# A change to a kernel

A Trainium2 kernel in raw Bass. Each change is traced through the code before it is run; then its result is given, and at the end why.

## The inputs

From the reference program:

~~~python
kernel_name = 'mk_perceiver_d1_seqx_r2_522e7c'
~~~

The reference program's inputs, by name, type and shape:

~~~text
x: float32 [1, 256, 512]
ctx_1024: float32 [1, 25088, 512]
L0_xattn_Wq: float32 [512, 512]
L0_xattn_Wk: float32 [512, 512]
L0_xattn_Wv: float32 [512, 512]
L0_xattn_gq: float32 [32]
L0_xattn_bq: float32 [32]
L0_xattn_gk: float32 [32]
L0_xattn_bk: float32 [32]
L0_xattn_Wp: float32 [512, 512]
L0_xattn_bp: float32 [512]
L0_attn_qkv_w: float32 [512, 1536]
L0_attn_qkv_b: float32 [1536]
L0_attn_out_w: float32 [512, 512]
L0_attn_out_b: float32 [512]
L0_ffn_ln_g: float32 [512]
L0_ffn_ln_b: float32 [512]
L0_ffn_router_w: float32 [512, 8]
L0_ffn_up_W: float32 [8, 512, 2048]
L0_ffn_up_b: float32 [8, 2048]
L0_ffn_down_W: float32 [8, 2048, 512]
L0_ffn_down_b: float32 [8, 512]
L0_ffn_spec0_W: float32 [2, 2048, 2048]
L0_ffn_spec0_b: float32 [2, 2048]
L0_ffn_ln0_g: float32 [2, 2048]
L0_ffn_ln0_b: float32 [2, 2048]
L0_ffn_spec1a_W: float32 [2, 2048, 1024]
L0_ffn_spec1a_b: float32 [2, 1024]
L0_ffn_spec1b_W: float32 [2, 1024, 2048]
L0_ffn_spec1b_b: float32 [2, 2048]
L0_ffn_ln1_g: float32 [2, 2048]
L0_ffn_ln1_b: float32 [2, 2048]
L0_ffn_spec2_W: float32 [2, 2048, 2048]
L0_ffn_spec2_b: float32 [2, 2048]
~~~

## The kernel

This version passes the check below. Parts that the changes do not touch are left out, as marked.

~~~python
from contextlib import ExitStack
import concourse.bass as bass
from concourse import mybir
TOK, C, H, D = 256, 512, 16, 32
NK = 25088
P = 128
TT, CT = TOK // P, C // P
KT = NK // P
HG = P // D
DR = D - 1
CR = H * DR
# ... lines 12 to 18 stand in the diff
RAW = 2
LAYERS = [
    ("up0", "gelu", 4, "xn", "h1", 0),
# ... lines 22 to 33 left out
OUT_TILES = {"up0": 16, "up1": 16, "up2": 16, "up3": 16, "spec0": 16, "spec1a": 8, "spec1b": 16,
# ... lines 35 to 37 left out
NORM_OUT = {"spec0": "h2", "spec1b": "h1"}
# ... lines 39 to 52 left out
CHUNKS = {n: layer_chunks(n, kt) for n, _, kt, *_ in LAYERS}
# ... lines 54 to 68 left out
COLS, BIAS_COLS = {}, 0
# ... lines 70 to 73 left out
BIAS = {"up0": ("up_b", 0), "up1": ("up_b", 1), "up2": ("up_b", 2), "up3": ("up_b", 3),
        "spec0": ("spec0_b", 0), "spec1a": ("spec1a_b", 0), "spec1b": ("spec1b_b", 0),
        "spec2": ("spec2_b", 0)}
# ... lines 77 to 83 stand in the diff
            return scope.enter_context(nc.sbuf_tensor(name, shape, dt))
        def ps(name, shape, scope):
            return scope.enter_context(nc.psum_tensor(name, shape, f32))
        def sem(name):
            return life.enter_context(nc.semaphore(name))
        named = {}
        def once(name):
            if name not in named:
                named[name] = sem(name)
            return named[name]
# ... lines 94 to 97 left out
        basis = sb("basis", [P, HG * DR], f32, setup)
        head_vecs = sb("head_vecs", [P, 4, D], f32, setup)
        x_t = sb("x_t", [P, CT, TOK], f32, setup)
# ... lines 101 to 107 stand in the diff
        w_hi, w_lo = [], []
        for i in range(WR):
            if i == WR // 2:
                late_slots = ExitStack()
                qkv_w = sb("qkv_w", [P, CT, 3 * C], f32, late_slots)
                wp = sb("wp", [P, CT, C], f32, late_slots)
# ... lines 114 to 120 stand in the diff
        neg_half = sb("neg_half", [P, 1])
        stat = sb("stat", [P, 4, 32])
        row_stat = sb("row_stat", [P, TT, 6])
# ... lines 124 to 126 left out
        router_w = sb("router_w", [P, CT, E])
        early = ExitStack()
        rows = sb("bias_rows", [P, 5, C], f32, early)
# ... lines 130 to 136 stand in the diff
        wk_lo = sb("wk_lo", [P, CT, CR], f32r, attn)
        wv_hi = sb("wv_hi", [P, CT, C], f32r, attn)
        wv_lo = sb("wv_lo", [P, CT, C], f32r, attn)
        q_hi = sb("q_hi", [P, NG, TOK], f32r, attn)
        q_lo = sb("q_lo", [P, NG, TOK], f32r, attn)
        k_c = sb("k_centred", [P, H, DR], f32, attn)
        k_sq = sb("k_sq", [P, H, DR], f32, attn)
# ... lines 144 to 158 stand in the diff
        qkv = sb("qkv", [P, TT, 3 * C], f32, mid)
        qk_t = sb("qk_t", [P, 2, NG, TOK], f32, mid)
        first_scores = sb("first_scores", [P, HG, NG, P], f32, mid)
        later_scores = sb("later_scores", [P, HG, NG, P], f32, mid)
        mid_t = sb("mid_t", [P, CT, TOK], f32, mid)
# ... lines 164 to 170 stand in the diff
        early.close()
        psum_m = ExitStack()
        mid_ps = ps("mid_ps", [P, 8, 512], psum_m)
        psum_m.close()
        cross_bank, x1_bank, key_sum_bank = (2, 3), ((4, 5), (6, 7)), (4, 5)
# ... lines 176 to 186 left out
        hid["xn"] = (sb("xn_hi", [P, CT, TOK], f32r, ffn), sb("xn_lo", [P, CT, TOK], f32r, ffn))
# ... lines 188 to 199 left out
        ffn.close()
        def as_rows(t):
# ... lines 202 to 209 stand in the diff
        k_kept = sem("k_kept")
        k_var_made, k_dev_made = sem("k_var_made"), sem("k_dev_made")
        k_normed = sem("k_normed")
        k_blocked = sem("k_blocked")
# ... lines 214 to 220 stand in the diff
        f_made = sem("f_made")
        f_read = sem("f_read")
        h_made = sem("h_made")
        pre_added, mean_made = sem("pre_added"), sem("mean_made")
        mean_copied, centred = sem("mean_copied"), sem("centred")
        sq_made, sq_added, var_made = sem("sq_made"), sem("sq_added"), sem("var_made")
        root_step, scaled = sem("root_step"), sem("scaled")
        applied = sem("applied")
        y_made, y_read = sem("y_made"), sem("y_read")
        done = sem("done")
# ... lines 231 to 245 stand in the diff
        def one(t, i):
            return t[:, i] if isinstance(i, int) else t[:, bass.ds(i, 1)].rearrange("p o t -> p (o t)")
# ... lines 248 to 258 left out
        def spread_tiles(name, q, i):
            if name not in APPLY_IN:
                return ()
            per = FT // CHUNKS[name]
# ... lines 263 to 270 left out
        @block.sync
        def _(sp):
# ... lines 273 to 287 stand in the diff
            sp.wait_ge(once("q_parts_made"), 1)
# ... lines 289 to 295 stand in the diff
            def get_keys(it, r):
# ... lines 297 to 310 stand in the diff
                    sp.dma_start(w_raw[i][:], a["w"][bass.ds(it * RAW + i, 1)]
                                 .rearrange("o p n -> (o p) n")).then_inc(w_in[i], 16)
            for i in range(TT):
                sp.wait_ge(y_read, 2 + TT * HALVES * len(DOWNS) - TT + i + 1)
                sp.dma_start(out[:, i], x[:, i]).then_inc(done, 16)
            sp.wait_ge(done, 16 * TT)
        @block.gpsimd
        def _(pool):
            g = nc.gpsimd
            own, count = sem("pool_own"), [0]
            def link(ins):
                count[0] += 1
                ins.then_inc(own, 1)
                pool.wait_ge(own, count[0])
# ... lines 325 to 339 left out
            link(g.affine_select(out=c3, in_=c3, compare_op=ALU.not_equal, fill=float(D) ** -0.5,
                                 base=-DR, pattern=[[-D, HG], [0, DR]], channel_multiplier=1))
# ... lines 342 to 360 stand in the diff
                if not last:
                    low_part(it, r + 1)
                deviation(it, r)
            low_part(0, 0)
# ... lines 365 to 383 stand in the diff
            g.memset(ones[:], 1.0).then_inc(once("mid_consts"), 1)
            def half_deviations(tag, first, n):
# ... lines 386 to 392 left out
            g.tensor_tensor(x[:], x[:], repeat(rows[:, 1], TT), ALU.add).then_inc(once("x1_offset"), 1)
# ... lines 394 to 398 left out
                .then_inc(once("router_consts"), 1)
            half_deviations("x2", 4, 2)
# ... lines 401 to 437 stand in the diff
                s.activation(w_hi[i][:], w_raw[i % RAW][:], ACT.Copy).then_inc(w_hi_made, 1)
            high(0, 0, 0, 0)
            high(0, 0, 0, 1)
            for i in range(TT):
                act.wait_ge(once("x1n_turned"), i + 1)
                s.activation(mid_t[:, 2:4, i * P:(i + 1) * P],
                             mid_ps[:, x1_bank[i][1], 0:2 * P].rearrange("p (c t) -> p c t", c=2),
                             ACT.Copy).then_inc(once("x1_t_high"), 1)
            def exponential(i, which):
                act.wait_ge(once("qk_min_made"), 2 * i + (1 if which == K else 2))
                part = qk_min[:, i, which * C:(which + 1) * C]
                s.activation(part, part, ACT.Exp).then_inc(once("qk_exp"), 1)
            def copy_turned(i, which):
                act.wait_ge(once("qk_turned"), 2 * i + (1 if which == K else 2))
                s.activation(qk_t[:, which, :, i * P:(i + 1) * P],
                             mid_ps[:, turned_bank[i, which]].rearrange("p (g t) -> p g t", g=NG),
                             ACT.Copy).then_inc(once("qk_t_made"), 1)
# ... lines 455 to 464 left out
            s.activation(mid_t[:, :, 0:P], mid_ps[:, first_values_bank].rearrange("p (c t) -> p c t", c=CT),
                         ACT.Copy).then_inc(once("first_values_t"), 1)
            act.wait_ge(once("old_scores"), 1)
            for h in (3, 2, 0, 1):
                s.activation(first_scores[:, h], mid_ps[:, old_bank[h]].rearrange("p (g t) -> p g t", g=NG),
                             ACT.Copy).then_inc(once("old_copied"), 1)
            for j in range(2):
                act.wait_ge(once("later_values"), j + 1)
                s.activation(mid_t[:, 2 * j:2 * j + 2, P:TOK],
                             mid_ps[:, later_values_bank[j], 0:TOK].rearrange("p (c t) -> p c t", c=2),
                             ACT.Copy).then_inc(once("later_values_t"), 1)
            high(0, 0, 0, 3)
            act.sem_inc(f_read, 4)
            act.wait_ge(once("bias_cols_in"), 16)
            def column(key, half, q, per_q, more):
                first, per = COLS[key]
# ... lines 481 to 505 left out
            for half in range(HALVES):
                for name, kind, kt, src, dst, e in LAYERS:
                    per = OUT_TILES[name] // CHUNKS[name]
# ... lines 509 to 513 left out
                    for q in quads(act, name, kt):
                        for i in range(4):
                            for n in spread_tiles(name, q, i):
                                apply(half, APPLY_IN[name], n)
                            for j in range(per):
                                n = i * per + j
                                slot = n % 4
# ... lines 521 to 535 left out
                                else:
                                    if name in APPLY_IN:
                                        act.wait_ge(applied, half * (2 * FT) + (q * (4 * per) + n + 1))
# ... lines 539 to 542 left out
                            step, norm = hook(name, q, i)
# ... lines 544 to 546 left out
        def _(dve):
            v = nc.vector
            own, count = sem("dve_own"), [0]
            def link(ins):
                count[0] += 1
                ins.then_inc(own, 1)
                dve.wait_ge(own, count[0])
# ... lines 554 to 570 left out
            def layernorm(dst, src, cen, sqr, eps, tag, meanwhile):
# ... lines 572 to 575 left out
                dve.sem_inc(once(tag + "_read"), 1)
# ... lines 577 to 579 left out
                    .then_inc(once(tag + "_var"), 1)
                meanwhile()
# ... lines 582 to 631 stand in the diff
            dve.wait_ge(once("wv_in"), 16)
            link(v.tensor_copy(wv_hi[:], wv[:]))
# ... lines 634 to 640 stand in the diff
                link(v.tensor_copy(wk_hi[:, c], wk_ps))
                link(v.tensor_tensor(wk_lo[:, c], wk_ps, wk_hi[:, c].bitcast(f32), ALU.subtract))
            dve.sem_inc(once("wk_split"), 1)
# ... lines 644 to 663 left out
            v.tensor_copy(tmp[:, :, D - 1], stat[:, 0, 0:TT * H]).then_inc(once("q_rows_made"), 1)
            dve.wait_ge(once("q_turned"), 1)
            link(v.tensor_copy(q_hi[:], q_turned_in))
            v.tensor_tensor(q_lo[:], q_turned_in, q_hi[:].bitcast(f32), ALU.subtract)\
# ... lines 668 to 687 stand in the diff
                link(v.tensor_tensor(x[:, i], x[:, i], mid_ps[:, cross_bank[i]], ALU.add))
                link(v.bn_stats(row_stat[:, i], x[:, i]))
# ... lines 690 to 705 left out
            def feature(i, which):
                n = 3 * i + (1 if which == K else 2)
                part = slice(which * C, (which + 1) * C)
# ... lines 709 to 804 left out
            def low_tile(half, q, per_q, name, dst, n):
                dve.wait_ge(f_read, at(half, TILES_HALF, q, per_q, FILL_BASE[name] + n + 1 + 4))
                hi, lo = (one(t, q * per_q + n) for t in hid[dst])
# ... lines 808 to 810 left out
            def low_applied(half, norm, n):
                dve.wait_ge(applied, half * (2 * FT) + FT * NORMS.index(norm) + n + 1)
                hi, lo = (t[:, n] for t in hid[NORM_OUT[norm]])
# ... lines 814 to 816 left out
            def normalisation(half, step, norm):
                k0 = NORMS.index(norm) if norm else 0
                var, root, scratch = moment[:, 1], moment[:, 2], moment[:, 3]
                if step == "mean":
# ... lines 821 to 823 left out
                    for k in range(4):
                        part = pre[:, 4 * k:4 * k + 4]
# ... lines 826 to 853 left out
                if step == "scale":
                    for k in range(4):
                        part = pre[:, 4 * k:4 * k + 4]
# ... lines 857 to 864 left out
            def add_expert(half, name, e, i):
# ... lines 866 to 871 left out
                v.scalar_tensor_tensor(x[:, i], y_ps[:, i], rt[:, 5, i, (E // 2) * half + e:(E // 2) * half + e + 1],
                                       x[:, i], ALU.mult, ALU.add).then_inc(y_read, 1)
            def router_step(name, q, i):
                if (name, q, i) == ("spec1b", 0, 0):
                    dve.wait_ge(once("gates_turned"), 1)
                    v.tensor_copy(gate_t[:], m_ps[0:E, 0, TOK:2 * TOK]).then_inc(once("gate_t_made"), 1)
                if (name, q, i) == ("spec1b", 1, 0):
                    dve.wait_ge(once("x_with_rows"), 1)
                    for t in range(TT):
                        dve.wait_ge(y_made, t + 1)
                        v.tensor_tensor(x[:, t], x[:, t], y_ps[:, t], ALU.add).then_inc(y_read, 1)
            for half in range(HALVES):
                for name, kind, kt, src, dst, e in LAYERS:
                    per = OUT_TILES[name] // CHUNKS[name]
# ... lines 886 to 910 left out
        def _(pe):
            t = nc.tensor
            def turn_rows(dst, src_rows, made, turned):
                for i in range(TT):
                    pe.wait_ge(once(made), i + 1)
                    for c in range(CT):
                        ins = t.transpose(dst(c, i), src_rows[:, i, c * P:(c + 1) * P], ident[:])
                    ins.then_inc(once(turned), 1)
            pe.wait_ge(once("consts"), 1)
            pe.wait_ge(once("wk_in"), 16)
            for c in range(CT):
                for b in range(CT):
# ... lines 923 to 929 stand in the diff
                for c in range(CT):
                    ins = t.matmul(kv_ps[:, i], x_t[:, c, i * P:(i + 1) * P], wq[:, c],
                                   start=(c == 0), stop=(c == CT - 1))
            ins.then_inc(once("q_made"), 1)
            def project(it, r, which, c, n):
                hi, lo = ((wk_hi, wk_lo), (wv_hi, wv_lo))[which]
                left, right = ((ctx_hi, hi), (ctx_lo, hi), (ctx_hi, lo))[n]
                n_out = (CR, C)[which]
                ins = t.matmul(kv_ps[:, which, 0:n_out], left[r % 2][:, c], right[:, c],
# ... lines 939 to 994 stand in the diff
                    ins = t.transpose(q_turned_in[:, grp, i * P:(i + 1) * P],
                                      big[1][:, i, grp * P:(grp + 1) * P], ident[:])
# ... lines 997 to 1027 stand in the diff
            turn_rows(lambda c, i: mid_ps[:, x1_bank[i][c // 2], c % 2 * P:(c % 2 + 1) * P], xn, "x1n_made",
                      "x1n_turned")
            def piece(i, which):
# ... lines 1031 to 1049 left out
            def lin_scores(banks, keys, queries, made):
                for grp in range(NG):
                    for h in range(HG):
                        own = slice(D * h, D * h + D)
# ... lines 1054 to 1057 left out
            def lin_values(dst, grp, keys, scores, start, stop):
                for h in range(HG):
                    first = 2 * C + P * grp + D * h
# ... lines 1061 to 1073 left out
            pe.sem_inc(w_used, 2)
# ... lines 1075 to 1142 left out
            for half in range(HALVES):
                for name, kind, kt, src, dst, e in LAYERS:
                    s_hi, s_lo = hid[src]
                    per = OUT_TILES[name] // CHUNKS[name]
# ... lines 1147 to 1152 left out
                    for q in quads(pe, name, kt):
                        for i in range(4):
                            pe.wait_ge(w_lo_made, at(half, CHUNKS_HALF, q, 4, CHUNK_BASE[name] + i + 1))
                            if kind == "down":
                                hi, lo = (w[i][:].rearrange("p (f n) -> p f n", f=4) for w in (w_hi, w_lo))
# ... lines 1158 to 1170 left out
                            for j in range(per):
                                n = i * per + j
                                slot = n % 4
# ... lines 1174 to 1208 left out
    for half in range(HALVES):
# ... lines 1210 to 1245 left out
~~~

## The check

Each version is built for the chip and then run in the instruction-level simulator with its race detector on. The run must end, and the outputs must be finite and agree with the reference within bounds. A version can fail by a data race, a semaphore race, a deadlock, NaN or inf, wrong values, a read of memory that it has not written, or a refusal by the build. The simulator fills memory that was never written with NaN and refuses most reads of bytes that still belong to an earlier tile. The race detector takes semaphore waits and drains, with what follows from them, as order. Queue order serves between TensorE's matmuls and transposes, except in the row-tile case below; on another engine it does not order a compute instruction's write after an earlier compute instruction's read, whatever the distance. It also counts as data races, when nothing orders them, two engines on one PSUM bank and 32-partition quadrant, reads included; two matmuls from different row tiles of one tiling mode into one bank and quadrant; and two Pool instructions in which different Q7 cores both read or both write the same 16 partitions, the cores being counted from each operand's start partition. A wait on an engine's compute instruction covers its earlier compute instructions. Most reads of SBUF or PSUM bytes last written under another tensor's name are refused, padding included.

## Change 1, to the kernel above

~~~diff
--- before.py
+++ after.py
@@ -12,7 +12,7 @@
 NG = H // HG
 F, E, HALVES = 2048, 8, 2
 FT = F // P
-UNROLL = 4
+UNIT = 3
 Q, K, V = 0, 1, 2
 CHUNK = 2048
 WR = 4
@@ -77,7 +77,7 @@
 def perceiver_block(nc, a, out, NKT=KT):
     f32, f32r = mybir.dt.float32, mybir.dt.float32r
     ALU, ACT, AX = mybir.AluOpType, mybir.ActivationFunctionType, mybir.AxisListType.X
-    nq = (NKT - 4) // UNROLL
+    last_unit = (NKT - 1) // UNIT
     life = ExitStack()
     with life:
         def sb(name, shape, dt=f32, scope=life):
@@ -101,7 +101,7 @@
         big = [sb(f"setup_big{i}", [P, TT, C], f32, setup) for i in range(2)]
         setup.close()
         first_slots = ExitStack()
-        early_probs = [sb(f"even_probs{i}", [P, HG, 2, TOK], f32, first_slots) for i in range(2)]
+        probs = [sb(f"probs{i}", [P, 6, 2, TOK], f32, first_slots) for i in range(2)]
         k_blocks = [sb(f"k_blocks{i}", [P, HG, C // HG], f32, first_slots) for i in range(2)]
         k_rows = [sb(f"k_rows{i}", [P, HG, C // HG], f32, first_slots) for i in range(2)]
         first_slots.close()
@@ -114,7 +114,13 @@
                 late_slots.close()
             w_hi.append(sb(f"w_hi{i}", [P, CHUNK], f32r))
             w_lo.append(sb(f"w_lo{i}", [P, CHUNK], f32r))
-        w_raw = [sb(f"w_raw{i}", [P, CHUNK]) for i in range(RAW)]
+        w_raw = [sb("w_raw0", [P, CHUNK])]
+        lent = ExitStack()
+        kt_hi, kt_lo = [sb("kt_hi2", [P, NG, P], f32r, lent)], [sb("kt_lo2", [P, NG, P], f32r, lent)]
+        v_sb = [sb(f"v_sb{i}", [P, C], f32, lent) for i in (4, 5)]
+        lent.close()
+        w_raw.append(sb("w_raw1", [P, CHUNK]))
+        o_sum = sb("o_sum", [P, NG, TOK])
         x = sb("x_rows", [P, TT, C])
         xn = sb("x_norm", [P, TT, C])
         ident = sb("ident", [P, P])
@@ -130,7 +136,7 @@
         out_w = sb("out_w", [P, CT, C], f32, early)
         lnv = sb("ln_rows", [P, 2, C], f32, early)
         attn = ExitStack()
-        raw = [sb(f"ctx_raw{i}", [P, CT, P], f32, attn) for i in range(4)]
+        raw = [sb(f"ctx_raw{i}", [P, CT, P], f32, attn) for i in range(3)]
         ctx_hi = [sb(f"ctx_hi{i}", [P, CT, P], f32r, attn) for i in range(2)]
         ctx_lo = [sb(f"ctx_lo{i}", [P, CT, P], f32r, attn) for i in range(2)]
         wk_hi = sb("wk_hi", [P, CT, CR], f32r, attn)
@@ -144,15 +150,13 @@
         k_var = sb("k_var", [P, 3, H], f32, attn)
         k_eps = sb("k_eps", [P, 1], f32, attn)
         k_n = sb("k_n", [P, H, D], f32, attn)
-        kt_hi = [sb(f"kt_hi{i}", [P, NG, P], f32r, attn) for i in range(2)]
-        kt_lo = [sb(f"kt_lo{i}", [P, NG, P], f32r, attn) for i in range(2)]
-        v_sb = [sb(f"v_sb{i}", [P, C], f32, attn) for i in range(4)]
-        probs = [early_probs, [sb(f"odd_probs{i}", [P, HG, 2, TOK], f32, attn) for i in range(2)]]
-        zeros = probs[1][1][:, 0].rearrange("p j t -> p (j t)")
+        kt_hi = [sb(f"kt_hi{i}", [P, NG, P], f32r, attn) for i in range(2)] + kt_hi
+        kt_lo = [sb(f"kt_lo{i}", [P, NG, P], f32r, attn) for i in range(2)] + kt_lo
+        v_sb = [sb(f"v_sb{i}", [P, C], f32, attn) for i in range(4)] + v_sb
+        probs += [sb(f"probs{i}", [P, 6, 2, TOK], f32, attn) for i in (2, 3)]
         psum_a = ExitStack()
-        o_ps = ps("o_ps", [P, NG, TOK], psum_a)
         kv_ps = ps("kv_ps", [P, 2, C], psum_a)
-        s_ps = ps("s_ps", [P, HG, 2, TOK], psum_a)
+        s_ps = ps("s_ps", [P, 6, 2, TOK], psum_a)
         psum_a.close()
         attn.close()
         mid = ExitStack()
@@ -164,7 +168,6 @@
         causal = sb("causal", [P, P], f32, mid)
         ones = sb("ones", [P, P], f32, mid)
         norm = sb("norm", [P, TT, H], f32, mid)
-        o_t = sb("o_t", [P, NG, TOK], f32, mid)
         qk_min = sb("qk_min", [P, TT, 2 * C], f32, mid)
         qk_new = sb("qk_new", [P, TT, 2 * C], f32, mid)
         mid.close()
@@ -202,8 +205,10 @@
             return t.rearrange("p a b -> p (a b)").rearrange("p (t c) -> p t c", t=TT)
         nx_t, nx = pre[:, 0:CT], as_rows(pre[:, 8:12])
         q_turned_in = s_ps[:, 0:2].rearrange("p a b t -> p (a b) t")
+        x_turned_in = s_ps[:, 4:6].rearrange("p a b t -> p (a b) t")
+        o_ps = kv_ps[:].rearrange("p a (g t) -> p (a g) t", g=2)
         k_dram = [nc.dram_tensor(f"k_dram{i}", (P, HG, C // HG), f32).ap() for i in range(2)]
-        raw_in = [sem(f"raw_in{i}") for i in range(4)]
+        raw_in = [sem(f"raw_in{i}") for i in range(3)]
         ctx_hi_made, ctx_lo_made = sem("ctx_hi_made"), sem("ctx_lo_made")
         k_made, v_made = sem("k_made"), sem("v_made")
         k_sq_made, k_sum_made = sem("k_sq_made"), sem("k_sum_made")
@@ -214,7 +219,9 @@
         k_put = [sem(f"k_put{i}") for i in range(2)]
         k_moved = [sem(f"k_moved{i}") for i in range(2)]
         kt_hi_made, kt_lo_made = sem("kt_hi_made"), sem("kt_lo_made")
-        s_made, probs_made, av_made = sem("s_made"), sem("probs_made"), sem("av_made")
+        s_made, probs_made = sem("s_made"), sem("probs_made")
+        attended_first, attended_low, attended_high = sem("attended_first"), sem("attended_low"), sem("attended_high")
+        summed_low, summed_high = sem("summed_low"), sem("summed_high")
         v_copied = sem("v_copied")
         w_in = [sem(f"w_in{i}") for i in range(RAW)]
         w_hi_made, w_lo_made, w_used = sem("w_hi_made"), sem("w_lo_made"), sem("w_used")
@@ -231,15 +238,16 @@
         def wait(eng, s, v):
             if not isinstance(v, int) or v > 0:
                 eng.wait_ge(s, v)
-        def n_of(it, r, per=1, more=0):
-            if isinstance(it, int):
-                return per * (4 * it + r) + more
-            return it * (4 * per) + (per * r + more)
+        def times(it, per, more):
+            return per * it + more if isinstance(it, int) else it * per + more
+        def tile_of(it, r, more=0):
+            return times(it, 2 * UNIT, r + more)
+        def unit_of(it, u, more=0):
+            return times(it, 2, u + more)
+        def runs_of(it, u, more=0):
+            return times(it, 8, 4 * u - 2 + more)
         def moved(it, r, per=1):
-            more = 16 * per * (r // 2 + 1)
-            return 32 * per * it + more if isinstance(it, int) else it * (32 * per) + more
-        def is_first(it, r, t):
-            return isinstance(it, int) and 4 * it + r == t
+            return times(it, 48 * per, 16 * per * (r // 2 + 1))
         def at(half, per_half, q, per_q, more):
             v = half * per_half + more
             return v if isinstance(q, int) and q == 0 else v + q * per_q
@@ -273,15 +281,14 @@
             for name, dst in (("x", x), ("wq", wq), ("wk", wk), ("wv", wv), ("head_vecs", head_vecs)):
                 sp.dma_start(dst[:], a[name]).then_inc(once(name + "_in"), 16)
             def load_ctx(it, r):
-                wait(sp, ctx_lo_made, n_of(it, r, 1, -3))
-                t = n_of(it, r)
+                wait(sp, ctx_lo_made, tile_of(it, r, -2))
+                t = tile_of(it, r)
                 tile = a["ctx"][t] if isinstance(t, int) else \
                     a["ctx"][bass.ds(t, 1)].rearrange("o p n -> (o p) n")
-                sp.dma_start(raw[r][:].rearrange("p a b -> p (a b)"), tile).then_inc(raw_in[r], 16)
-            for r in range(4):
+                sp.dma_start(raw[r % 3][:].rearrange("p a b -> p (a b)"), tile).then_inc(raw_in[r % 3], 16)
+            for r in range(3):
                 load_ctx(0, r)
-            for i in range(RAW):
-                sp.dma_start(w_raw[i][:], a["w"][i]).then_inc(w_in[i], 16)
+            sp.dma_start(w_raw[0][:], a["w"][0]).then_inc(w_in[0], 16)
             for name, dst in (("bias_rows", rows), ("out_w", out_w), ("ln_rows", lnv),
                               ("router_w", router_w), ("down_b", down_b), ("bias_cols", vec)):
                 sp.dma_start(dst[:], a[name]).then_inc(once(name + "_in"), 16)
@@ -289,7 +296,7 @@
             for name, dst in (("wp", wp), ("qkv_w", qkv_w)):
                 sp.dma_start(dst[:], a[name]).then_inc(once(name + "_in"), 16)
             def put_keys(it, r):
-                sp.wait_ge(k_blocked, n_of(it, r, 1, 1))
+                sp.wait_ge(k_blocked, tile_of(it, r, 1))
                 for b in range(HG):
                     sp.dma_start(k_dram[r % 2][:, b].rearrange("(q d) n -> d q n", q=HG),
                                  k_blocks[r % 2][b * D:(b + 1) * D]).then_inc(k_put[r % 2], 16)
@@ -297,14 +304,18 @@
                 sp.wait_ge(k_put[r % 2], moved(it, r, HG))
                 sp.dma_start(k_rows[r % 2][:], k_dram[r % 2])\
                     .then_inc(k_moved[r % 2], 16)
-            with sp.Fori(1, NKT // 4) as it:
-                for r in range(4):
-                    put_keys(it, r - 4)
-                    load_ctx(it, r)
-                    get_keys(it, r - 4)
-            for r in range(4):
-                put_keys(NKT // 4 - 1, r)
-                get_keys(NKT // 4 - 1, r)
+            def step(it, r, more=True):
+                put_keys(it, r)
+                if more:
+                    load_ctx(it, r + 3)
+                get_keys(it, r)
+            with sp.Fori(0, NKT // 6) as it:
+                for r in range(6):
+                    step(it, r)
+            for r in range(NKT // 6 * 6, NKT):
+                step(0, r, more=(r + 3 < NKT))
+            sp.wait_ge(attended_high, last_unit + 1)
+            sp.dma_start(w_raw[1][:], a["w"][1]).then_inc(w_in[1], 16)
             with sp.Fori(1, HALVES * CHUNKS_HALF // RAW) as it:
                 for i in range(RAW):
                     sp.wait_ge(w_lo_made, it * RAW + (i - RAW + 1))
@@ -342,19 +353,18 @@
             g.affine_select(out=c3, in_=c3, compare_op=ALU.not_equal, fill=1.0 - SPREAD, base=0,
                             pattern=[[-D, HG], [-1, DR]], channel_multiplier=1).then_inc(once("consts"), 1)
             link(g.memset(k_n[:, :, D - 1:D], 1.0))
-            g.memset(zeros, 0.0).then_inc(once("zeros_made"), 1)
             deviations(TT, "x")
             def low_part(it, r):
-                pool.wait_ge(ctx_hi_made, n_of(it, r, 1, 1))
-                wait(pool, v_made, n_of(it, r, 1, -1))
-                g.tensor_tensor(ctx_lo[r % 2][:], raw[r % 4][:], ctx_hi[r % 2][:].bitcast(f32),
+                pool.wait_ge(ctx_hi_made, tile_of(it, r, 1))
+                wait(pool, v_made, tile_of(it, r, -1))
+                g.tensor_tensor(ctx_lo[r % 2][:], raw[r % 3][:], ctx_hi[r % 2][:].bitcast(f32),
                                 ALU.subtract).then_inc(ctx_lo_made, 1)
             def deviation(it, r):
-                pool.wait_ge(k_sum_made, n_of(it, r, 1, 1))
+                pool.wait_ge(k_sum_made, tile_of(it, r, 1))
                 g.tensor_tensor(k_var[:, 1], k_var[:, 0], k_eps[:].to_broadcast([P, H]), ALU.add)\
                     .then_inc(k_var_made, 1)
-                pool.wait_ge(k_var_made, n_of(it, r, 1, 1))
-                wait(pool, k_normed, n_of(it, r))
+                pool.wait_ge(k_var_made, tile_of(it, r, 1))
+                wait(pool, k_normed, tile_of(it, r))
                 g.tensor_tensor(k_var[:, 2], k_var[:, 1], neg_half[:].to_broadcast([P, H]), ALU.pow)\
                     .then_inc(k_dev_made, 1)
             def step(it, r, last=False):
@@ -365,19 +375,18 @@
             low_part(0, 1)
             deviations(TT * H, "q")
             deviation(0, 0)
-            step(0, 1)
-            step(0, 2)
-            step(0, 3)
-            with pool.Fori(0, nq - 1) as it:
-                for r in range(4, 8):
+            for r in range(1, 6):
+                step(0, r)
+            with pool.Fori(1, NKT // 6) as it:
+                for r in range(6):
                     step(it, r)
-            for r in range(4, 8):
-                step(nq - 1, r, last=(r == 7))
+            for r in range(NKT // 6 * 6, NKT):
+                step(0, r, last=(r == NKT - 1))
             pool.wait_ge(once("xn_made"), TT)
             pool.wait_ge(once("bias_rows_in"), 16)
             g.tensor_tensor(x[:], x[:], repeat(rows[:, 0], TT), ALU.add).then_inc(once("x_offset"), 1)
-            pool.wait_ge(once("o_low"), 1)
-            pool.wait_ge(once("o_high"), 1)
+            pool.wait_ge(summed_low, last_unit + 1)
+            pool.wait_ge(summed_high, last_unit + 1)
             link(g.memset(causal[:], 1.0))
             link(g.affine_select(out=causal[:], in_=causal[:], compare_op=ALU.is_ge, fill=0.0, base=0,
                                  pattern=[[1, P]], channel_multiplier=-1))
@@ -401,37 +410,42 @@
         @block.scalar
         def _(act):
             s = nc.scalar
-            def sigmoid(it, r, half):
-                act.wait_ge(s_made, n_of(it, r, 2, half + 1))
-                wait(act, av_made, n_of(it, r, 2, half - 1))
-                s.activation(probs[r % 2][half][:], s_ps[:], ACT.Sigmoid).then_inc(probs_made, 1)
+            def sigmoid(it, u, run):
+                act.wait_ge(s_made, runs_of(it, u, run + 1))
+                if run == 0:
+                    wait(act, attended_first, unit_of(it, u))
+                else:
+                    wait(act, attended_high, unit_of(it, u))
+                s.activation(probs[run][:], s_ps[:], ACT.Sigmoid).then_inc(probs_made, 1)
             def square(it, r):
-                act.wait_ge(k_made, n_of(it, r, 1, 1))
-                wait(act, k_sum_made, n_of(it, r))
+                act.wait_ge(k_made, tile_of(it, r, 1))
+                wait(act, k_sum_made, tile_of(it, r))
                 s.activation(k_sq[:].rearrange("p h d -> p (h d)"), kv_ps[:, 0, 0:CR], ACT.Square,
                              scale=float(D) ** -0.5).then_inc(k_sq_made, 1)
-                wait(act, k_normed, n_of(it, r))
+                wait(act, k_normed, tile_of(it, r))
                 s.activation(k_c[:].rearrange("p h d -> p (h d)"), kv_ps[:, 0, 0:CR], ACT.Copy)\
                     .then_inc(k_kept, 1)
-            def two_tiles(it, r):
-                square(it, r)
-                for half in range(2):
-                    sigmoid(it, r - 2, half)
-                square(it, r + 1)
-                for half in range(2):
-                    sigmoid(it, r - 1, half)
-            square(0, 0)
-            square(0, 1)
-            two_tiles(0, 2)
-            with act.Fori(0, nq) as it:
-                two_tiles(it, 4)
-                two_tiles(it, 6)
-            for half in range(2):
-                sigmoid(nq, 2, half)
-            for half in range(2):
-                sigmoid(nq, 3, half)
-            act.wait_ge(av_made, 2 * (NKT + 1))
-            s.activation(o_t[:, 2:4], o_ps[:, 2:4], ACT.Copy).then_inc(once("o_high"), 1)
+            def unit(it, u):
+                sigmoid(it, u, 0)
+                sigmoid(it, u, 1)
+                square(it, UNIT * u + 1)
+                sigmoid(it, u, 2)
+                square(it, UNIT * u + 2)
+                sigmoid(it, u, 3)
+                square(it, UNIT * u + 3)
+            for r in range(UNIT):
+                square(0, r)
+            act.wait_ge(s_made, 1)
+            s.activation(probs[0][:], s_ps[:], ACT.Sigmoid).then_inc(probs_made, 1)
+            square(0, UNIT)
+            act.wait_ge(s_made, 2)
+            s.activation(probs[1][:, 0:HG, 0], s_ps[:, 0:HG, 0], ACT.Sigmoid).then_inc(probs_made, 1)
+            with act.Fori(0, (last_unit - 1) // 2) as it:
+                unit(it, 1)
+                unit(it, 2)
+            for run in range(4):
+                sigmoid(0, last_unit, run)
+            act.wait_ge(attended_high, last_unit + 1)
             def high(half, q, base, i):
                 act.wait_ge(w_in[i % RAW], at(half, 8 * CHUNKS_HALF, q, 32, 8 * base + 16 * (i // 2 + 1)))
                 act.wait_ge(w_used, at(half, CHUNKS_HALF, q, 4, base + i + 1))
@@ -582,50 +596,61 @@
                 dve.wait_ge(once(tag + "_dev"), 1)
                 link(v.tensor_tensor(dst, cen, per_row(stat[:, 2, 0:n], w), ALU.mult))
             def high_part(it, r):
-                if isinstance(it, int) and 4 * it + r >= NKT:
+                if isinstance(it, int) and 2 * UNIT * it + r >= NKT:
                     return
-                if isinstance(it, int):
-                    dve.wait_ge(raw_in[r % 4], 16 * (it + r // 4 + 1))
-                else:
-                    dve.wait_ge(raw_in[r % 4], it * 16 + 16 * (r // 4 + 1))
-                wait(dve, v_made, n_of(it, r, 1, -1))
-                v.tensor_copy(ctx_hi[r % 2][:], raw[r % 4][:]).then_inc(ctx_hi_made, 1)
+                dve.wait_ge(raw_in[r % 3], times(it, 32, 16 * (r // 3 + 1)))
+                wait(dve, v_made, tile_of(it, r, -1))
+                v.tensor_copy(ctx_hi[r % 2][:], raw[r % 3][:]).then_inc(ctx_hi_made, 1)
             def split_keys(it, r):
                 dve.wait_ge(k_moved[r % 2], moved(it, r))
-                wait(dve, s_made, n_of(it, r, 2, -2))
-                hi, lo = (k[r % 2][:].rearrange("p g (b k) -> p b g k", b=HG) for k in (kt_hi, kt_lo))
+                if not isinstance(it, int) or r >= UNIT:
+                    u, place = (r - 1) // UNIT, (r - 1) % UNIT
+                    dve.wait_ge(s_made, runs_of(it, u, place + 2))
+                hi, lo = (k[r % 3][:].rearrange("p g (b k) -> p b g k", b=HG) for k in (kt_hi, kt_lo))
                 rows_ = k_rows[r % 2][:].rearrange("p b (g k) -> p b g k", g=NG)
                 v.tensor_copy(hi, rows_).then_inc(kt_hi_made, 1)
-                dve.wait_ge(kt_hi_made, n_of(it, r, 1, 1))
+                dve.wait_ge(kt_hi_made, tile_of(it, r, 1))
                 v.tensor_tensor(lo, rows_, hi.bitcast(f32), ALU.subtract).then_inc(kt_lo_made, 1)
             def copy_values(it, r):
-                dve.wait_ge(v_made, n_of(it, r, 1, 1))
-                wait(dve, av_made, n_of(it, r, 2, -4))
-                v.tensor_copy(v_sb[r % 4][:], kv_ps[:, 1]).then_inc(v_copied, 1)
+                dve.wait_ge(v_made, tile_of(it, r, 1))
+                if not isinstance(it, int) or r >= 2 * UNIT:
+                    dve.wait_ge(attended_high, unit_of(it, (r - 1) // UNIT, 0))
+                v.tensor_copy(v_sb[r % 6][:], kv_ps[:, 1]).then_inc(v_copied, 1)
             def sum_squares(it, r):
-                dve.wait_ge(k_sq_made, n_of(it, r, 1, 1))
+                dve.wait_ge(k_sq_made, tile_of(it, r, 1))
                 v.tensor_reduce(k_var[:, 0], k_sq[:], AX, ALU.add).then_inc(k_sum_made, 1)
             def normalise(it, r):
-                dve.wait_ge(k_kept, n_of(it, r, 1, 1))
-                dve.wait_ge(k_dev_made, n_of(it, r, 1, 1))
-                wait(dve, k_blocked, n_of(it, r))
+                dve.wait_ge(k_kept, tile_of(it, r, 1))
+                dve.wait_ge(k_dev_made, tile_of(it, r, 1))
+                wait(dve, k_blocked, tile_of(it, r))
                 v.tensor_tensor(k_n[:, :, 0:DR], k_c[:], per_row(k_var[:, 2], DR), ALU.mult)\
                     .then_inc(k_normed, 1)
-                dve.wait_ge(k_normed, n_of(it, r, 1, 1))
-                wait(dve, kt_lo_made, n_of(it, r, 1, -1))
+                dve.wait_ge(k_normed, tile_of(it, r, 1))
+                wait(dve, kt_lo_made, tile_of(it, r, -1))
                 v.transpose(k_blocks[r % 2][:].rearrange("p q (g k) -> p q g k", g=NG),
                             k_n[:].rearrange("p (g q) d -> p q g d", g=NG)).then_inc(k_blocked, 1)
-            def two_tiles(it, r):
+            def sum_outputs(it, u, first=False):
+                for half, attended, summed in ((0, attended_low, summed_low), (1, attended_high, summed_high)):
+                    part = slice(2 * half, 2 * half + 2)
+                    dve.wait_ge(attended, unit_of(it, u, 1))
+                    if first:
+                        v.tensor_copy(o_sum[:, part], o_ps[:, part]).then_inc(summed, 1)
+                    else:
+                        dve.wait_ge(summed, unit_of(it, u))
+                        v.tensor_tensor(o_sum[:, part], o_sum[:, part], o_ps[:, part], ALU.add).then_inc(summed, 1)
+            def step(it, r, split=True):
                 high_part(it, r + 1)
                 sum_squares(it, r)
-                split_keys(it, r - 1)
+                copy_values(it, r)
+                if split:
+                    split_keys(it, r - 1)
                 normalise(it, r)
-                copy_values(it, r)
-                high_part(it, r + 2)
-                sum_squares(it, r + 1)
-                split_keys(it, r)
-                normalise(it, r + 1)
-                copy_values(it, r + 1)
+            def unit(it, u, first=False):
+                sum_outputs(it, u - 1, first)
+                split_keys(it, UNIT * u)
+                step(it, UNIT * u + 1, split=False)
+                step(it, UNIT * u + 2)
+                step(it, UNIT * u + 3)
             dve.wait_ge(once("consts"), 1)
             dve.wait_ge(once("x_in"), 16)
             layernorm_rows(xn, x, "x")
@@ -634,7 +659,7 @@
             v.tensor_tensor(wv_lo[:], wv[:], wv_hi[:].bitcast(f32), ALU.subtract)\
                 .then_inc(once("wv_split"), 1)
             dve.wait_ge(once("xn_turned"), TT)
-            v.tensor_copy(x_t[:], o_ps[:]).then_inc(once("x_t_made"), 1)
+            v.tensor_copy(x_t[:], x_turned_in).then_inc(once("x_t_made"), 1)
             dve.wait_ge(once("wk_centred"), 1)
             for c in range(CT):
                 wk_ps = s_ps[:, c].rearrange("p j t -> p (j t)")[:, 0:CR]
@@ -668,20 +693,18 @@
                 .then_inc(once("q_parts_made"), 1)
             normalise(0, 0)
             copy_values(0, 0)
-            high_part(0, 2)
-            sum_squares(0, 1)
-            split_keys(0, 0)
-            normalise(0, 1)
-            copy_values(0, 1)
-            two_tiles(0, 2)
-            with dve.Fori(0, nq - 1) as it:
-                two_tiles(it, 4)
-                two_tiles(it, 6)
-            two_tiles(nq - 1, 4)
-            two_tiles(nq - 1, 6)
-            split_keys(nq, 3)
-            dve.wait_ge(av_made, 2 * (NKT + 1) - 1)
-            v.tensor_copy(o_t[:, 0:2], o_ps[:, 0:2]).then_inc(once("o_low"), 1)
+            for r in range(1, UNIT + 1):
+                step(0, r)
+            unit(0, 1, first=True)
+            unit(0, 2)
+            with dve.Fori(0, (last_unit - 5) // 2) as it:
+                unit(it, 3)
+                unit(it, 4)
+            unit(0, last_unit - 2)
+            unit(0, last_unit - 1)
+            sum_outputs(0, last_unit - 1)
+            split_keys(0, NKT - 1)
+            sum_outputs(0, last_unit)
             dve.wait_ge(once("x_offset"), 1)
             for i in range(TT):
                 dve.wait_ge(once("cross_made"), i + 1)
@@ -923,7 +946,7 @@
                     dst = s_ps[:, c].rearrange("p j t -> p (j t)")[:, b * HG * DR:(b + 1) * HG * DR]
                     ins = t.matmul(dst, wk[:, b, c * P:(c + 1) * P], basis[:], start=True, stop=True)
             ins.then_inc(once("wk_centred"), 1)
-            turn_rows(lambda c, i: o_ps[:, c, i * P:(i + 1) * P], xn, "xn_made", "xn_turned")
+            turn_rows(lambda c, i: x_turned_in[:, c, i * P:(i + 1) * P], xn, "xn_made", "xn_turned")
             pe.wait_ge(once("x_t_made"), 1)
             pe.wait_ge(once("wq_in"), 16)
             for i in range(TT):
@@ -939,56 +962,76 @@
                                start=(c == 0 and n == 0), stop=(c == CT - 1 and n == 2))
                 if c == CT - 1 and n == 2:
                     ins.then_inc((k_made, v_made)[which], 1)
-            def projection(it, r, first, last):
-                for m in range(first, last):
+            def projection(it, r):
+                for m in range(24):
                     if m == 0:
-                        pe.wait_ge(ctx_lo_made, n_of(it, r, 1, 1))
-                        wait(pe, k_kept, n_of(it, r))
+                        pe.wait_ge(ctx_lo_made, tile_of(it, r, 1))
+                        wait(pe, k_kept, tile_of(it, r))
                     if m == 12:
-                        wait(pe, v_copied, n_of(it, r))
+                        wait(pe, v_copied, tile_of(it, r))
                     project(it, r, m // 12, m % 12 // 3, m % 3)
-            def scores(it, r, half):
-                pe.wait_ge(kt_lo_made, n_of(it, r, 1, 1))
-                wait(pe, probs_made, n_of(it, r, 2, half))
-                hi, lo = kt_hi[r % 2], kt_lo[r % 2]
-                for j in range(2):
-                    grp = 2 * half + j
-                    for n, (k, q) in enumerate(((hi, q_hi), (hi, q_lo), (lo, q_hi))):
-                        for h in range(HG):
-                            own = slice(D * h, D * h + D)
-                            ins = t.matmul(s_ps[:, h, j], k[own, grp], q[own, grp],
-                                           start=(n == 0), stop=(n == 2))
+            def slot(n):
+                return n % 6, n // 6
+            def scores(it, u, run):
+                wait(pe, probs_made, runs_of(it, u, run))
+                for k in range(UNIT):
+                    number = UNIT * run + k
+                    r, grp = UNIT * u - 2 + number // NG, number % NG
+                    if k == 0 or grp == 0:
+                        pe.wait_ge(kt_lo_made, tile_of(it, r, 1))
+                    ins = score_group(r, grp, k)
                 ins.then_inc(s_made, 1)
-            def attend(it, r, half):
-                pe.wait_ge(probs_made, n_of(it, r, 2, half + 1))
-                pe.wait_ge(v_copied, n_of(it, r, 1, 1))
-                for j in range(2):
-                    grp = 2 * half + j
+            def score_group(r, grp, k):
+                hi, lo = kt_hi[r % 3], kt_lo[r % 3]
+                for n, (key, q) in enumerate(((hi, q_hi), (hi, q_lo), (lo, q_hi))):
                     for h in range(HG):
-                        first = P * grp + D * h
-                        ins = t.matmul(o_ps[D * h:D * h + D, grp], v_sb[r % 4][:, first:first + D],
-                                       probs[r % 2][half][:, h, j], start=False, stop=False, skip_group_check=True)
-                ins.then_inc(av_made, 1)
-            def two_tiles(it, r, attended=True):
-                projection(it, r, 0, 24)
-                scores(it, r - 2, 0)
-                for tile in (r - 4, r - 3) if attended else ():
-                    for half in range(2):
-                        attend(it, tile, half)
-                scores(it, r - 2, 1)
-                projection(it, r + 1, 0, 12)
-                scores(it, r - 1, 0)
-                projection(it, r + 1, 12, 24)
-                scores(it, r - 1, 1)
-            pe.wait_ge(once("zeros_made"), 1)
+                        own = slice(D * h, D * h + D)
+                        bank, side = slot(HG * k + h)
+                        ins = t.matmul(s_ps[:, bank, side], key[own, grp], q[own, grp],
+                                       start=(n == 0), stop=(n == 2))
+                return ins
+            def attend(r, grp, number, start=False):
+                for h in range(HG):
+                    first = P * grp + D * h
+                    bank, side = slot(HG * (number % UNIT) + h)
+                    ins = t.matmul(o_ps[D * h:D * h + D, grp], v_sb[r % 6][:, first:first + D],
+                                   probs[number // UNIT][:, bank, side], start=start, stop=False,
+                                   skip_group_check=True)
+                return ins
+            def attend_unit(it, u):
+                first = UNIT * u - 2
+                pe.wait_ge(probs_made, runs_of(it, u, 4))
+                pe.wait_ge(v_copied, tile_of(it, first, 2 * UNIT))
+                pe.wait_ge(k_kept, tile_of(it, first, 2 * UNIT))
+                for grp in range(3):
+                    ins = attend(first, grp, grp, start=(grp != 1))
+                ins.then_inc(attended_first, 1)
+                for j in (1, 2):
+                    for grp in (0, 1):
+                        ins = attend(first + j, grp, NG * j + grp)
+                ins.then_inc(attended_low, 1)
+                attend(first, 3, 3)
+                for j in (1, 2):
+                    for grp in (2, 3):
+                        ins = attend(first + j, grp, NG * j + grp)
+                ins.then_inc(attended_high, 1)
+            def free_of_outputs(it, u):
+                pe.wait_ge(summed_low, unit_of(it, u, 1))
+                pe.wait_ge(summed_high, unit_of(it, u, 1))
+            def unit(it, u):
+                scores(it, u, 0)
+                attend_unit(it, u - 1)
+                scores(it, u, 1)
+                free_of_outputs(it, u - 1)
+                projection(it, UNIT * u + 1)
+                scores(it, u, 2)
+                projection(it, UNIT * u + 2)
+                scores(it, u, 3)
+                projection(it, UNIT * u + 3)
             pe.wait_ge(once("wk_split"), 1)
-            for i in range(2):
-                ins = t.matmul(o_ps[:, 2 * i:2 * i + 2].rearrange("p g t -> p (g t)"), zeros[:, 0:P],
-                               zeros, start=True, stop=True)
-            ins.then_inc(av_made, 2)
             pe.wait_ge(once("wv_split"), 1)
             pe.wait_ge(once("q_read"), 1)
-            projection(0, 0, 0, 24)
+            projection(0, 0)
             pe.wait_ge(once("q_rows_made"), 1)
             for grp in range(NG):
                 for i in range(TT):
@@ -997,31 +1040,59 @@
             ins.then_inc(once("q_turned"), 1)
             pe.wait_ge(once("q_parts_made"), 1)
             pe.sem_inc(w_used, 2)
-            projection(0, 1, 0, 24)
-            two_tiles(0, 2, attended=False)
-            with pe.Fori(0, nq) as it:
-                two_tiles(it, 4)
-                two_tiles(it, 6)
-            scores(nq, 2, 0)
-            for tile in (0, 1):
-                for half in range(2):
-                    attend(nq, tile, half)
-            scores(nq, 2, 1)
-            scores(nq, 3, 0)
-            for half in range(2):
-                attend(nq, 2, half)
-            scores(nq, 3, 1)
-            for half in range(2):
-                attend(nq, 3, half)
+            projection(0, 1)
+            projection(0, 2)
+            pe.wait_ge(kt_lo_made, 1)
+            for grp in range(3):
+                ins = score_group(0, grp, grp)
+            ins.then_inc(s_made, 1)
+            projection(0, 3)
+            pe.wait_ge(probs_made, 1)
+            score_group(0, 3, 0).then_inc(s_made, 1)
+            scores(0, 1, 0)
+            pe.wait_ge(probs_made, 2)
+            pe.wait_ge(v_copied, UNIT + 1)
+            pe.wait_ge(k_kept, UNIT + 1)
+            attend(0, 0, 0, start=True)
+            attend(0, 1, 1).then_inc(attended_low, 1)
+            attend(0, 2, 2, start=True).then_inc(attended_first, 1)
+            attend(0, 3, 3).then_inc(attended_high, 1)
+            scores(0, 1, 1)
+            free_of_outputs(0, 0)
+            projection(0, 4)
+            scores(0, 1, 2)
+            projection(0, 5)
+            scores(0, 1, 3)
+            projection(0, 6)
+            unit(0, 2)
+            with pe.Fori(0, (last_unit - 3) // 2) as it:
+                unit(it, 3)
+                unit(it, 4)
+            first = UNIT * last_unit - 2
+            scores(0, last_unit, 0)
+            attend_unit(0, last_unit - 1)
+            scores(0, last_unit, 1)
+            free_of_outputs(0, last_unit - 1)
+            for run in range(4):
+                pe.wait_ge(probs_made, runs_of(0, last_unit, run + 1))
+                for k in range(UNIT):
+                    number = UNIT * run + k
+                    grp = number % NG
+                    ins = attend(first + number // NG, grp, number, start=(number in (0, 2)))
+                    if number == NG * 2 + 1:
+                        ins.then_inc(attended_low, 1)
+                if run < 2:
+                    scores(0, last_unit, run + 2)
+            ins.then_inc(attended_high, 1)
             def cross(c, i):
-                return t.matmul(mid_ps[:, cross_bank[i]], o_t[:, c, i * P:(i + 1) * P], wp[:, c],
+                return t.matmul(mid_ps[:, cross_bank[i]], o_sum[:, c, i * P:(i + 1) * P], wp[:, c],
                                 start=(c == 0), stop=(c == CT - 1))
             pe.wait_ge(once("wp_in"), 16)
-            pe.wait_ge(once("o_low"), 1)
+            pe.wait_ge(summed_low, last_unit + 1)
             for c in range(2):
                 for i in range(TT):
                     cross(c, i)
-            pe.wait_ge(once("o_high"), 1)
+            pe.wait_ge(summed_high, last_unit + 1)
             for i in range(TT):
                 cross(2, i)
                 cross(3, i).then_inc(once("cross_made"), 1)
~~~

### Trace

1. Hunks in order.
- `UNROLL` becomes `UNIT = 3`; `last_unit = 195 // 3 = 65`.
- `probs0/1` grow to `[P, 6, 2, TOK]`; `probs2/3` sit in `attn`.
- Scope `lent` holds `kt_hi2`, `kt_lo2`, `v_sb4`, `v_sb5`, then `w_raw1` takes those bytes. `o_sum` is new and lifelong.
- `raw` 4 to 3, `kt` 3 slots, `v_sb` 6; `s_ps` has 6 banks; `o_ps` becomes a view of `kv_ps`; `o_t` and `zeros` go.
- `x_turned_in` is `s_ps` banks 4 and 5. Semaphores `attended_*`, `summed_*` replace `av_made`.
- New counters `tile_of`, `unit_of`, `runs_of`, `moved`.
- SP: loop of 6, late load of `w_raw[1]`. Pool: loop of 6, waits on `summed_*`.
- ACT: four sigmoid runs per unit. DVE: `sum_outputs`. PE: `slot`, `scores`, `attend_unit`, prologue, tail, `cross` on `o_sum`.

2. Space, per partition. PSUM: `kv_ps` 2 banks plus `s_ps` 6 x 2048 B gives 8, a fit. `first_slots`: 2 x 12 KiB + 4 x 2 KiB = 32 KiB, the size of two `w_hi`/`w_lo` pairs. `lent`: 2+2+2+2 = 8 KiB, the size of `w_raw1`. `attn`: -2 (raw), -8 (two v slots fewer? no: four remain, so 0), +8 (probs 16 to 24); `o_sum` +4. Growth is about 10 KiB; lines 94 to 97 and 124 to 126 are left out, so the total cannot be formed.

3. Counters. With global unit U = 2·it+u, `tile_of` is the global tile, `runs_of` is 4U-2+more. `moved(it, r)` = 48·it + 16(r//2+1): tile 6·it+r is use 3·it + r//2 + 1 of its parity slot, and r = -1 does not occur on SP. On DVE `split_keys(it, 9)`: tile 6·it+9, 48·it+80, matching. Slots `r % 3`, `r % 6`, `r % 2` all divide the period 6. Unit U scores tiles 3U-2..3U and projects 3U+1..3U+3. PE: prologue units 0, 1; `unit(0,2)`; loop 31 trips, units 3..64, projecting up to tile 195; tail 65. ACT: 32 trips, units 1..64. DVE: units 1, 2, loop 30 trips 3..62, then 63, 64, `sum_outputs` 64, 65. `summed_*` reach 66 = `last_unit + 1`. The totals agree.

4. Do row tiles collide in `s_ps`? `slot(4k+h)`: k=0 banks 0..3 side 0; k=1 banks 4, 5 side 0, banks 0, 1 side 1; k=2 banks 2..5 side 1. Within one group the four row tiles h take four distinct banks. Across groups of the same run they do not: bank 0 is written by k=0, h=0 (key partitions 0..31) and by k=1, h=2 (n=6, partitions 64..95). Bank 1: h=1 then h=3 (n=7). Bank 2: h=2 then h=0 (n=8). Bank 4: h=0 (n=4) then h=2 (n=10). Each output `s_ps[:, bank, side]` spans all 128 partitions, so all four quadrants are shared. All these matmuls have 32-row operands `key[own, grp]`, one tiling mode. In the earlier code `s_ps[:, h, j]` gave bank h to row tile h alone.

5. Is anything between group k=0 and k=1? In `scores` the only waits are `probs_made` at the top and `pe.wait_ge(kt_lo_made, ...)` when `k == 0 or grp == 0`. In the prologue:
`pe.wait_ge(kt_lo_made, 1)`, then `for grp in range(3): ins = score_group(0, grp, grp)`, one `then_inc(s_made, 1)` after the last. No wait on any PE instruction separates group 0 from group 1. The `kt_lo_made` wait refers to DVE work that precedes both groups, so it cannot cover group 0. The Trainium skill, page "PSUM — Partial Sum Buffer", states that different row tiles may not access one bank at the same time, that software must synchronise them, and that such writes raise a collision. The check gives queue order between TensorE matmuls no weight across row tiles of one tiling mode that write one bank and quadrant. So group 0's h=0 matmul into bank 0 and group 1's h=2 matmul into bank 0 are an unordered pair: a data race, on every schedule, at tile 0.

6. Does something fail before that point? PE writes `wk_centred` into `s_ps` banks 0..3, then the transposes into banks 4, 5; DVE reads `x_turned_in` after `xn_turned` reaches TT, which covers the earlier matmuls. The banks are disjoint from the `wk_ps` reads, both on DVE. `projection(0,1)` waits `ctx_lo_made>=2`, `k_kept>=1`, `v_copied>=1`; Pool's `low_part(0,1)`, ACT's `square(0,0)` and `copy_values(0,0)` supply them. `projection(0,2)` needs `ctx_lo_made>=3`: DVE `step(0,1)` does `high_part(0,2)` after `v_made>=1`, Pool `step(0,1)` follows; `v_copied>=2` comes from the same DVE step. `kt_lo_made>=1` comes from `split_keys(0,0)` after SP's `get_keys(0,0)`; the `load_ctx(0,3)` before it waits `ctx_lo_made>=1`, already met. The prologue scores are reached. They overwrite `q_turned_in` after `pe.wait_ge(once("q_parts_made"), 1)`, and banks 4, 5 after `x_t_made`.

7. Written-bits. A `start` on bank 0 side 1 clears that bank's bits after side 0's group has issued all three terms, so no open sum is lost. In `attend_unit`, grp 0 starts bank 0 per quadrant, grp 1 finds bits clear and overwrites, grp 2 starts bank 1, grp 3 overwrites. Tail: starts at numbers 0 and 2 give the same pattern.

8. `o_ps` over `kv_ps`. `attend_unit(U)` waits `v_copied` and `k_kept` at 3U-2+6 = 3U+4, covering tiles to 3U+3+... unit U+1 has not yet projected, so the last projected tile is 3U+3, count 3U+4, an exact match. `free_of_outputs` precedes the next projection. `sum_outputs` reads bank 0 after `attended_low` while PE goes on in bank 1 only: separate banks. The `link`-like wait `dve.wait_ge(summed, unit_of(it, u))` orders the `o_sum` update.

9. `probs` reuse. `sigmoid(U, 0)` waits `attended_first>=U`, set after numbers 0..2 of unit U-1 have read `probs[0]`; runs 1..3 wait `attended_high>=U`. Prologue `attend(0,3,3)` reads `probs[1][:, h, 0]`, which the partial sigmoid wrote. `w_raw[1]` is loaded after `attended_high>=66`, covering the last PE reads of `lent`. `split_keys` for tile 3 waits `s_made>=runs_of(0,0,4)=2`, covering tile 0's scores.

10. Weighing. The counts, aliasing and written-bits close. SBUF space could not be summed, which leaves a small risk of refusal. The fault found is the pair of matmuls from row tiles 0 and 2 into `s_ps` bank 0 with no wait between them, certain on every schedule and met at the first prologue scores. The forecast is a data race.

Verdict before the run: it fails with a data race (chance of passing: 14 in 100).

### Result

The version failed with a data race.

~~~text
PsumBankConflict: PSUM bank conflict (core 0): PE WRITE(s_ps) and the earlier PE WRITE(s_ps) both use PSUM bank 2, partitions 0-31, and nothing orders them: the earlier instruction is PE instruction #121 and engine PE is only synchronized with PE instructions through #88. PSUM collision: two Tensor Engine matmuls from different row tiles (stationary operands at SBUF partitions 0 and 64, tiling mode 32x128) write the same PSUM bank quadrant (partitions 0-127 and 0-127) without ordering. The PE array runs different row tiles of one tiling mode concurrently; on trn2 this is NRT error 1004 (PSUM_COLLISION) at 4 or more fp32 columns per matmul and silently wrong sums at 1-2 columns.
Prior Instruction I-4592 :  PE Matmult out=[dt.float32@s_ps_set:[[3072, 128], [1, 256]]] in=[dt.float32r@q_hi_set:[[1024, 32], [1, 256]], dt.float32r@kt_lo0_set:[[512, 32], [1, 128]]] start_tensor_calc=False stop_tensor_calc=True tile_size=(32, 128) tile_position=(0, 0) 
Current Instruction I-4598 :  PE Matmult out=[dt.float32@s_ps_set+256:[[3072, 128], [1, 256]]] in=[dt.float32r@q_hi_set+65792:[[1024, 32], [1, 256]], dt.float32r@kt_hi0_set+32896:[[512, 32], [1, 128]]] start_tensor_calc=True stop_tensor_calc=False tile_size=(32, 128) tile_position=(64, 0) 
~~~

## Trying a fix

Steps 4 and 5 found this fault. The message's bank 2 is `s_ps` bank 0: I-4592 is head 0's closing `kt_lo0` term at offset 0, and I-4598 is head 2's first term of group 1 at offset 256. PE is synchronized only through #88, short of #121. Three half-bank slots per head force two shared banks, so a repair needs both a new `slot` and a wait.

~~~diff
--- before.py
+++ after.py
@@ -221,4 +221,5 @@
         kt_hi_made, kt_lo_made = sem("kt_hi_made"), sem("kt_lo_made")
         s_made, probs_made = sem("s_made"), sem("probs_made")
+        pair_made = sem("pair_made")
         attended_first, attended_low, attended_high = sem("attended_first"), sem("attended_low"), sem("attended_high")
         summed_low, summed_high = sem("summed_low"), sem("summed_high")
@@ -972,5 +973,5 @@
                     project(it, r, m // 12, m % 12 // 3, m % 3)
             def slot(n):
-                return n % 6, n // 6
+                return (n % HG, n // HG) if n < 2 * HG else (HG + n % 2, n % HG // 2)
             def scores(it, u, run):
                 wait(pe, probs_made, runs_of(it, u, run))
@@ -980,14 +981,18 @@
                     if k == 0 or grp == 0:
                         pe.wait_ge(kt_lo_made, tile_of(it, r, 1))
-                    ins = score_group(r, grp, k)
+                    ins = score_group(r, grp, k, runs_of(it, u, run))
                 ins.then_inc(s_made, 1)
-            def score_group(r, grp, k):
+            def score_group(r, grp, k, pairs=0):
                 hi, lo = kt_hi[r % 3], kt_lo[r % 3]
-                for n, (key, q) in enumerate(((hi, q_hi), (hi, q_lo), (lo, q_hi))):
-                    for h in range(HG):
-                        own = slice(D * h, D * h + D)
-                        bank, side = slot(HG * k + h)
-                        ins = t.matmul(s_ps[:, bank, side], key[own, grp], q[own, grp],
-                                       start=(n == 0), stop=(n == 2))
+                for heads in ((0, 1), (2, 3)) if k == 2 else ((0, 1, 2, 3),):
+                    for n, (key, q) in enumerate(((hi, q_hi), (hi, q_lo), (lo, q_hi))):
+                        for h in heads:
+                            own = slice(D * h, D * h + D)
+                            bank, side = slot(HG * k + h)
+                            ins = t.matmul(s_ps[:, bank, side], key[own, grp], q[own, grp],
+                                           start=(n == 0), stop=(n == 2))
+                    if heads == (0, 1):
+                        ins.then_inc(pair_made, 1)
+                        pe.wait_ge(pair_made, pairs)
                 return ins
             def attend(r, grp, number, start=False):
@@ -1045,5 +1050,5 @@
             pe.wait_ge(kt_lo_made, 1)
             for grp in range(3):
-                ins = score_group(0, grp, grp)
+                ins = score_group(0, grp, grp, 1)
             ins.then_inc(s_made, 1)
             projection(0, 3)
~~~

Banks 0 to 3 now belong to one head each. Banks 4 and 5 hold heads 0, 2 and 1, 3 of group 2, and the wait on `pair_made` separates them after complete sums. The count is 1 in the prologue, then 4U-2+run, which is `runs_of`. `attend` uses the same `slot`, and the partial sigmoid still reads banks 0 to 3, side 0. The risks are one more semaphore and a later fault that this one hid; the counters traced so far close, so a pass is likelier. Chance of passing: 77 in 100.

The patched version passed the check.

The pass confirms that the new `slot` and the `pair_made` count hold over the whole run, and the patched version was not run on a chip. The new `slot` and the wait were tested together, neither alone. The words before the run that a repair needs both say too much: waits between the groups would also order the shared banks under the old `slot`, and the new `slot` only leaves fewer places that need one. The patch cures the fault. It gives up the overlap, within the third group of a run, of heads 0 and 1 with heads 2 and 3. The printed score code shows no other place to mend.

## Why change 1 failed

The Trainium skill's page "PSUM — Partial Sum Buffer" gives the rule: different row tiles may not write one bank at once, and software must order them. The kernel before the change wrote `s_ps[:, h, j]`, one row tile per bank. A chip would likely be harmed: the page reports error 1004 from 4 fp32 columns up, and these matmuls write 256. Whether this pair overlaps there is not run.

The trace in hindsight. Steps 4 and 5 decided it and hold. Step 1 lists `moved` among the new counters, but it stood in the kernel already and is only rewritten. The space doubt of steps 2 and 10, left open for want of printed lines, is settled: the version built. Step 6 rested partly on left-out DVE prologue lines, and the run did reach the scores. Steps 7 to 9 lie beyond the stop, so the failing run did not test them; the patched version ran through the parts they describe and passed. Of the shared banks in step 4, the patched version gives banks 0 to 3 to one row tile each. Banks 4 and 5 stay shared between row tiles, ordered within a run by `pair_made`.

To carry over. When a change remaps row-tiled matmul outputs to PSUM banks, list for each bank which row tiles write it across consecutive groups, not only within one group. Where two row tiles of one tiling mode write the same bank and quadrant, the later matmul must be ordered after the earlier one's completion: by a semaphore wait on it or on a later PE matmul or transpose, by a wait on another engine's work that itself waited for it, or by a drain.
